# A change to a kernel

A Trainium2 kernel in Tile. Each change is traced through the code before it is run; then its result is given, and at the end why.

## The inputs

From the reference program:

~~~python
kernel_name = 'mk_conv_seq_d2_conv_nchw256_82dc86'
~~~

The reference program's inputs, by name, type and shape:

~~~text
x: float32 [2, 256, 64, 64]
L0_conv_conv_w: float32 [64, 256, 3, 3]
L0_conv_conv_b: float32 [64]
L0_conv_bn_gamma: float32 [64]
L0_conv_bn_beta: float32 [64]
L0_conv_bn_mean: float32 [64]
L0_conv_bn_var: float32 [64]
L0_conv_prelu_w: float32 [1]
L1_conv_g_w: float32 [128, 256]
L1_conv_g_b: float32 [128]
L1_conv_theta_w: float32 [128, 256]
L1_conv_theta_b: float32 [128]
L1_conv_phi_w: float32 [128, 256]
L1_conv_phi_b: float32 [128]
L1_conv_wf_w: float32 [1, 256]
L1_conv_wf_b: float32 [1]
L1_conv_wz_w: float32 [256, 128]
L1_conv_wz_b: float32 [256]
L1_conv_bn_gamma: float32 [256]
L1_conv_bn_beta: float32 [256]
L1_conv_bn_mean: float32 [256]
L1_conv_bn_var: float32 [256]
~~~

## The kernel

This version passes the check below. Parts that the changes do not touch are left out, as marked.

~~~python
from contextlib import ExitStack
import concourse.bass as bass
from concourse import mybir
from concourse.bass import ds, ts
from concourse.masks import make_identity
from concourse._compat import with_exitstack
F32 = mybir.dt.float32
BF16 = mybir.dt.bfloat16
I32 = mybir.dt.int32
U32 = mybir.dt.uint32
I16 = mybir.dt.int16
AF = mybir.ActivationFunctionType
# ... lines 13 to 16 left out
P = 128
HW = 64
N = HW * HW
CB = 512
NCB = N // CB
NT = N // P
CT = 2
CR = 64
CI = 128
G = 2
# ... lines 27 to 29 left out
UN = 2 * CB
NU = N // UN
# ... lines 32 to 35 left out
CG = CI + 3
# ... lines 37 to 40 left out
PARTS = [(0, 17), (17, 33), (33, 49), (49, 64)]
# ... lines 42 to 60 left out
        self.cost, self.fn, self.rank, self.lat, self.tie = cost, fn, rank, lat, tie
        self.take, self.free = take, free
# ... lines 63 to 65 left out
        self.after = after
# ... lines 67 to 74 left out
class Plan:
    LAG, OWN = 0.2, 0.06
    def __init__(self):
        self.free = {e: 0.0 for e in "PDAGS"}
        self.open = {e: [] for e in "PDAGS"}
        self.count, self.now, self.left = 0, 0.0, 0
    def task(self, cost, fn, rank=0, after=(), lat=0.0, take=None, free=None, **engines):
        self.count += 1
        t = Task(cost, fn, rank, tuple(after), lat, take, free, self.count)
        self.left += 1
        for d in t.after:
            if d.end is None:
                d.users.append(t)
                t.waits += 1
        if not t.waits:
            self.offer(t)
        return t
# ... lines 92 to 94 left out
    def let_go(self, t, after):
        t.after = tuple(after)
        for d in t.after:
            if d.end is None:
                d.users.append(t)
# ... lines 100 to 103 left out
    def offer(self, t):
        for e in t.cost:
# ... lines 106 to 108 left out
            self.open[e].append(t)
    def begin(self, t, e):
        at = max(t.ready[e], self.free[e])
        if t.take:
            r = t.take.ring
            if len(r.holds) >= r.n:
                f = r.holds[-r.n].freed
                if f is None:
                    return None
                at = max(at, f + self.LAG)
        return at
    def pick(self, e):
        best = None
        for t in self.open[e]:
            at = self.begin(t, e)
# ... lines 124 to 130 left out
    def run(self, until=lambda: False):
        while self.left and not until():
# ... lines 133 to 141 left out
            if t.take:
                t.take.ring.holds.append(t.take)
# ... lines 144 to 155 left out
def sparse_path(ctx: ExitStack, tc, a, out, rows_i):
# ... lines 157 to 161 left out
    one = ctx.enter_context(tc.tile_pool(name="one", bufs=1))
    room = ctx.enter_context(tc.tile_pool(name="room", bufs=1))
    work = ctx.enter_context(tc.tile_pool(name="work", bufs=2))
    small = ctx.enter_context(tc.tile_pool(name="small", bufs=1))
    dram = ctx.enter_context(tc.tile_pool(name="dram", bufs=1, space=DRAM))
    ps_sim = ctx.enter_context(tc.tile_pool(name="ps_sim", bufs=3, space=PSUM))
# ... lines 168 to 176 left out
    xs = []
    for b in range(B):
        x_sb = xpool.tile([P, CT, N], F32, name=f"x_{b}")
        xv = x[b].rearrange("(k p) n -> p k n", p=P)
        for r0, r1 in PARTS:
            for kc in range(CT):
                cols = ds(r0 * HW, (r1 - r0) * HW)
                nc.sync.dma_start(out=x_sb[:, kc, cols], in_=xv[:, kc, cols])
        xs.append(x_sb)
# ... lines 186 to 195 left out
    tp = room.tile([P, 4, CT * P], F32, name="tp", tag="S6")
# ... lines 197 to 220 left out
        nc.tensor.matmul(pw[:, 0, CT : CT + 1], lhsT=wb[:, 0], rhs=vci[:, 0:1], start=True, stop=False)
        nc.tensor.matmul(pw[:, 0, CT : CT + 1], lhsT=wb[:, 1], rhs=vci[:, 1:2], start=False, stop=True)
        nc.vector.tensor_copy(gw_sb[:, :, CI], pw[:, 0, 0:CT])
        nc.vector.tensor_copy(gw_sb[:, :, CI + 1], pw[:, 0, 0:CT])
        nc.vector.tensor_copy(gw_sb[:, :, CI + 2], pw[:, 1, 0:CT])
        nc.vector.tensor_add(gb_sb[:, CI : CI + 1], pw[:, 0, CT : CT + 1], vci[:, 4:5])
        nc.vector.memset(gb_sb[:, CI + 1 : CG], 0.0)
    def weight_biases():
        pc = ps_av.tile([P, CG], F32, name="pc", tag="av")
# ... lines 230 to 236 stand in the diff
        return j // 2 if j % 2 == h else NCB // 2 + j // 2
    us = wu[:, CT * 9 :].rearrange("p (d k y) o -> p d k y o", d=2, k=CT)
    w5 = w_sb.rearrange("p k (y x) o -> p k y x o", x=3)
    def tap_sums():
        for kc in range(CT):
            u, v = us[:, 0, kc], us[:, 1, kc]
            nc.vector.tensor_add(v, w5[:, kc, :, 0], w5[:, kc, :, 2])
            nc.vector.tensor_add(u, v, w5[:, kc, :, 1])
# ... lines 245 to 249 left out
    def pair_of(b, j):
        if j not in vs[b]:
            vs[b][j] = room.tile([P, CT, HW, HH], F32, name=f"v{j}_{b}", tag=f"S{j}")
        return vs[b][j]
    def combine(b, part, on, rank, after):
        r0, r1 = PARTS[part]
        engine = {"D": nc.vector, "G": nc.gpsimd}[on]
        xe = xs[b].rearrange("p k (h w d) -> p k h w d", w=HH, d=2)[:, :, r0:r1]
        x0, x1 = xe[:, :, :, :, 0], xe[:, :, :, :, 1]
        def outer(j, kc):
            v = pair_of(b, j)[:, kc, r0:r1]
# ... lines 261 to 265 left out
        def inner(j, kc):
            v = pair_of(b, j)[:, kc, r0:r1]
# ... lines 268 to 271 left out
        done = {}
        for j, fn, cost in ((0, outer, (0.87, 1.37)), (3, outer, (0.87, 1.37)), (1, inner, (0.67, 1.05)), (2, inner, (0.67, 1.05))):
            for kc in range(CT):
                c = {on: cost[on == "G"]}
                done[j, kc] = plan.task(c, lambda fn=fn, j=j, kc=kc: fn(j, kc), rank, after(kc))
        return done
    def conv(b, parts, rank, ready):
        got_e = {}
        def e_of():
            if not got_e:
                got_e[0] = room.tile([P, NCB, CB], F32, name=f"e_{b}", tag=f"S{4 + b}")
            return got_e[0]
        R = CB // HW
        all_pe, there, copied = [], [], []
        d = {}
        def taps_of(jp, g, n, j, dy):
# ... lines 288 to 290 left out
            for kc in range(CT):
                for h in range(2):
                    r = R * (2 * jp + h)
                    r0, r1 = max(r, 1 - dy), min(r + R, HW + 1 - dy)
                    nc.tensor.matmul(
                        d[jp, g][ts(h, CR), n, (r0 - r) * HH : (r1 - r) * HH],
                        lhsT=taps(j, kc, dy),
                        rhs=v[:, kc, r0 + dy - 1 : r1 + dy - 1],
# ... lines 299 to 305 left out
        def outer(jp):
            c, ps = d[jp, "c"], d[jp, "out"]
            y = d[jp, "y"] = work.tile([P, R * HH, 2], F32, name=f"y_{b}_{jp}", tag="wb")
            nc.vector.scalar_tensor_tensor(y[:, :, 0], ps[:, 0], s0, c[:, 0], ALU.mult, ALU.add)
            nc.vector.scalar_tensor_tensor(y[:, :, 1], ps[:, 1], ns0, c[:, 0], ALU.mult, ALU.add)
        def into_e(jp):
# ... lines 312 to 316 left out
            nc.vector.tensor_scalar(t, y, 0.0, prelu, ALU.min, ALU.mult)
# ... lines 318 to 320 left out
        for jp in range(NCB // 2):
# ... lines 322 to 325 left out
            for g, js in order:
                h = holds[g] = ring_av.hold()
                for n, j in enumerate(js):
                    for dy in (1, 0, 2):
                        after = [ready, *(parts[jp][j, kc] for kc in range(CT))] if dy == 1 else []
                        if n or dy != 1 or g == order[1][0]:
                            after.append(t)
# ... lines 333 to 336 left out
                        all_pe.append(t)
                ends[g] = t
            hc, hy = ring_y.hold(), ring_b.hold()
            t = plan.task({"A": 1.05}, lambda jp=jp: scaled(jp), rank - 30, [ends["in"], ready], take=hc, free=[holds["in"]])
            t = plan.task({"D": 0.96}, lambda jp=jp: outer(jp), rank - 30, [t, ends["out"]], take=hy, free=[holds["out"]])
            t = plan.task({"D": 2.05}, lambda jp=jp: into_e(jp), rank - 30, [t], free=[hc, hy])
            there.append(t)
            copied.append([plan.task({"S": 0.1}, lambda jp=jp, h=h: across(jp, h), rank - 30, [t], lat=2.6) for h in range(2)])
        return e_of, all_pe, there, copied
    def thresholds(b, e_of, there, rank):
        et = dram.tile([N, CR], F32, name=f"et_{b}")
# ... lines 348 to 356 left out
        def copied(jp):
            es = d[jp, "es"] = work.tile([P, 2, 4, CR], F32, name=f"es_{b}_{jp}", tag="wa")
            nc.scalar.copy(es, d[jp, "ps"][:, :, :, 0:CR])
# ... lines 360 to 366 left out
        def limits(jp):
# ... lines 368 to 373 left out
            nc.vector.tensor_scalar(thr, c, 1.0 - SLACK_REL, -1.0 - SLACK, ALU.mult, ALU.add)
            nc.vector.tensor_scalar_mul(both["nthr"][:, ts(jp, 8)], thr, -1.0)
            lim = both["lim"][:, ts(jp, 8)]
            nc.vector.tensor_scalar(lim, c, 1.5 * SLACK_REL, 1.0 + 1.5 * SLACK, ALU.mult, ALU.add)
        limited, saved = [], []
        for jp in range(NCB // 2):
            hs, hy, hb = ring_sim.hold(), ring_y.hold(), ring_b.hold()
            t = plan.task({"P": 0.5}, lambda jp=jp: turned(jp), rank, [there[jp]], take=hs)
            t = plan.task({"A": 0.6}, lambda jp=jp: copied(jp), rank, [t], take=hy, free=[hs])
            v = plan.task({"G": 1.1}, lambda jp=jp: squared(jp), rank, [t], take=hb)
            u = plan.task({"D": 1.2}, lambda jp=jp: limits(jp), rank, [v], free=[hb])
            limited.append(u)
            saved.append(plan.task({"S": 0.2}, lambda jp=jp: stored(jp), rank, [t, v], lat=2.6, free=[hy]))
        return et, both, limited, saved
    def unit(b, e, name, lhs, q):
        ps = ps_sim.tile([P, UN], F32, name=f"{name}_{b}_{q}", tag="sim")
# ... lines 390 to 392 left out
    def survey(b, e_of, both, there, copied, limited, accs, rank, ready):
        d, got_s = {}, {}
        def shared():
            if not got_s:
                got_s["over"] = small.tile([P, NT, NU], F32, name=f"over_{b}", tag="over")
# ... lines 398 to 407 left out
        def pair_product(i, q):
            e = e_of()
            ps = ps_sim.tile([P, UN], F32, name=f"sv{i}_{b}_{q}", tag="sim")
            for h in range(2):
                part = ts(h, CR)
                nc.tensor.matmul(
                    ps[:, ts(h, CB)],
                    lhsT=e[part, slot((i + h) // 4, h), ts((i + h) % 4, P)],
                    rhs=e[part, slot(2 * q + 1, h)],
# ... lines 417 to 420 left out
        def columns(e, i, q, acc, first):
            cols = ds(0 if i < 8 * q else CB, UN if i < 8 * q else CB)
            if e == "A":
                nc.scalar.copy(acc[:, cols], d[i, q][:, cols])
            elif first:
# ... lines 426 to 438 left out
        def turned(q, g, acc):
            ps = d["turn", q, g] = ps_av.tile([P, 4, P], F32, name=f"ct_{b}_{q}_{g}", tag="av")
            for k in range(4):
                nc.tensor.transpose(ps[:, k], acc[:, ts(4 * g + k, P)], ident)
        def column_top(q, g):
            nc.vector.tensor_reduce(got_s["col"][:, ds(8 * q + 4 * g, 4)], d["turn", q, g], AX.X, ALU.max)
        rest, turns, pes, chain = [first], {}, [], {}
# ... lines 446 to 450 left out
        def product_task(i, q, fn, h):
            t = plan.task({"P": 0.87}, fn, next_rank(), [there[q], there[i // 8], *copied[i // 8], *copied[q], first] + pes[-1:], take=h)
            pes.append(t)
            return t
        def columns_task(t, i, q, acc):
            r, half = rank + n / 100.0, i >= 8 * q
            if i == 0:
                cost = {"D": 0.66, "A": 0.6} if half else {"D": 1.22, "A": 1.02}
                before = [first] + turns.get(q - len(accs), [])
                u = plan.task(cost, lambda e: columns(e, i, q, acc, True), r, [t, *before])
# ... lines 461 to 464 left out
        def turn_task(q, g, acc):
            h = ring_av.hold()
            t = plan.task({"P": 0.5}, lambda: turned(q, g, acc), rank - 1, [chain[q]], take=h)
            turns.setdefault(q, []).append(t)
            rest.append(plan.task({"D": 0.7}, lambda: column_top(q, g), rank - 1, [t], free=[h]))
        for q in range(NU):
            acc = accs[q % len(accs)]
            for i in range(8 * q):
# ... lines 473 to 475 left out
                rest.append(
                    plan.task({"A": 1.28}, lambda i=i, q=q: rows_over(i, q), rank + n / 100.0, [u, limited[i // 8]], free=[h])
# ... lines 478 to 480 left out
            for i in range(8 * q, 8 * q + 4):
# ... lines 482 to 484 left out
                rest.append(
                    plan.task(
                        {"D": 1.25, "A": 1.28}, lambda e, i=i, q=q: own_row(e, i, q), rank + n / 100.0, [u, limited[i // 8]],
# ... lines 488 to 491 left out
            for i in range(8 * q + 4, 8 * q + 8, 2):
                h = ring_sim.hold()
                t = product_task(i, q, lambda i=i, q=q: pair_product(i, q), h)
                for k in (i, i + 1):
                    u = plan.task(
                        {"D": 0.73, "A": 0.78}, lambda e, k=k, q=q: own_row(e, k, q), rank + n / 100.0,
                        [t if k == i else u, limited[i // 8]], free=[h] if k > i else [],
                    )
                    rest.append(u)
# ... lines 501 to 512 left out
        return plan.task({"D": 1.85}, listing, rank - 1, rest + limited), lambda: got_s["flag"], pes
    def listed(b, et, flag_of, saved, flagged, got, rank, free_mask, free_ec):
# ... lines 515 to 521 left out
        def places():
            flag, pp = flag_of(), d["pp"]
            keep = d["keep"] = small.tile([NT, P], BF16, name=f"keep_{b}", tag="keep")
            nc.vector.tensor_scalar(keep, pp[0:NT, 2], -1.0, 2.0, ALU.mult, ALU.add)
            run = small.tile([P, NT], F32, name=f"run_{b}", tag="run")
            nc.vector.tensor_tensor_scan(run, onesq[:, 0:NT], pp[:, 1, 0:NT], 0.0, ALU.mult, ALU.add)
# ... lines 528 to 536 left out
            nc.vector.scalar_tensor_tensor(lo, hi, -float(P), pos, ALU.mult, ALU.add)
            off = small.tile([P, NT], F32, name=f"off_{b}", tag="off")
            nc.vector.tensor_scalar(off, flag, -float(2 * N), float(2 * N), ALU.mult, ALU.add)
# ... lines 540 to 545 left out
                ALU.is_equal,
            )
            val = d["val"] = small.tile([P, NT, 3, KB], BF16, name=f"val_{b}", tag="val")
            nc.vector.tensor_mul(val[:, :, 0], ohh, iota[:, 0:NT, None].to_broadcast([P, NT, KB]))
            nc.vector.tensor_scalar(val[:, :, 1], ohh, lane, None, ALU.mult)
            nc.vector.tensor_copy(val[:, :, 2], ohh)
            d["ohl"] = one.tile([P, 2, NT // 8, P], BF16, name=f"ohl_{b}", tag="top")
        def keep_out():
            kd = d["kd"] = dram.tile([1, N], BF16, name=f"kd_{b}")
            nc.sync.dma_start(out=kd.rearrange("o (t p) -> (o t) p", p=P), in_=d["keep"])
        def keep_in():
            if b == 0:
                mask = room.tile([P, N], BF16, name=f"mask_{b}", tag="S6")
            else:
                mask = one.tile([P, N], BF16, name=f"mask_{b}", tag="wu")
            nc.sync.dma_start(out=mask, in_=d["kd"].to_broadcast((P, N)))
            got["mask"] = mask
        def low_places(g):
            nc.vector.tensor_tensor(
                d["ohl"][:, g % 2],
                iota[:, None, :].to_broadcast([P, NT // 8, P]),
                d["lo"][:, ts(g, NT // 8), None].to_broadcast([P, NT // 8, P]),
                ALU.is_equal,
            )
        def numbers(g):
# ... lines 571 to 577 left out
        def indices():
# ... lines 579 to 581 left out
            nc.vector.scalar_tensor_tensor(row, lst[:, 0], float(P), lst[:, 1], ALU.mult, ALU.add)
# ... lines 583 to 589 left out
        def fetch_x(k):
            at = bass.IndirectOffsetOnAxis(ap=d["idx"][:, k : k + 1], axis=0)
            nc.gpsimd.indirect_dma_start(
# ... lines 593 to 596 left out
                element_offset=b * N * CT * P,
            )
        def twice():
            nc.scalar.copy(d["eb"][:, :, 1], d["eb"][:, :, 0])
# ... lines 601 to 604 left out
        def e_columns():
            ec = got["ec"] = one.tile([P, KB, P], F32, name=f"ec_{b}", tag="ec")
            nc.scalar.copy(ec, d["pe"])
        def x_scaled(k):
            got["xb"] = xbs[:, b]
            nc.scalar.mul(xbs[:, b, k], xbs[:, b, k], d["lst"][:, 2, k : k + 1])
        T = plan.task
        h, hj, hb, he = ring_av.hold(), ring_av.hold(), ring_b.hold(), ring_av.hold()
        t = T({"P": 0.9}, counts, rank, [flagged], take=h)
        pl = T({"D": 3.0}, places, rank, [t], free=[h])
        k_out = T({"S": 0.1}, keep_out, rank, [pl], lat=2.4)
        masked = T({"S": 0.1}, keep_in, rank, [k_out, *free_mask], lat=6.0)
        mms = []
        for g in range(8):
            t = T({"D": 0.68}, lambda g=g: low_places(g), rank, [pl] + mms[g - 2 : g - 1])
            mms.append(T({"P": 0.15}, lambda g=g: numbers(g), rank, [t] + mms[-1:], take=None if g else hj))
        ix = T({"D": 0.5}, indices, rank, [mms[-1]], free=[hj])
        fe = [T({"G": 1.28}, lambda k=k: fetch_e(k), rank, [ix, *saved], lat=2.6, take=None if k else hb) for k in range(KB)]
        fx = [T({"G": 1.28}, lambda k=k: fetch_x(k), rank, [fe[-1], flagged], lat=2.8) for k in range(KB)]
        t = T({"A": 0.45}, twice, rank, fe)
        t = T({"P": 0.5}, turned, rank, [t], take=he, free=[hb])
# ... lines 626 to 640 stand in the diff
        def product(k, q):
            d[k, q] = unit(b, e_of(), f"rw{k}", lambda h: got["ec"][ts(h, CR), k], q)
        def copied(k, q):
            if k not in zs:
                zs[k] = room.tile([P, N], F32, name=f"z_{b}_{k}", tag=f"S{k or 4 * b}")
            if "mq" not in d:
                d["mq"] = one.tile([P, KB, NU * 8], F32, name=f"mq_{b}", tag="mq")
                d["m8"] = small.tile([P, KB, 8], F32, name=f"m8_{b}", tag="m8")
            nc.scalar.copy(zs[k][:, ts(q, UN)], d.pop((k, q)))
        def top(k, q):
            nc.vector.max(d["mq"][:, k, ts(q, 8)], zs[k][:, ts(q, UN)])
        def threshold(k):
# ... lines 653 to 657 left out
            nc.vector.tensor_tensor_scan(cs, onesq[:, 0:8], z8, -1.0, ALU.mult, ALU.add)
# ... lines 659 to 663 left out
            nc.vector.scalar_tensor_tensor(nb, tau, -1.0, m8[:, k, 0:1], ALU.mult, ALU.subtract)
            nbs[k] = nb
        def relu(e, k, q):
            z = zs[k][:, ts(q, UN)]
            if e == "A":
# ... lines 669 to 671 left out
        done, pes = {}, []
        for k in range(KB):
            tops = []
            for q in range(NU):
                r = rank + (k * NU + q) / 100.0
                h = ring_sim.hold()
                t = plan.task({"P": 0.87}, lambda k=k, q=q: product(k, q), r, [ecs], take=h)
                pes.append(t)
                t = plan.task({"A": 1.02}, lambda k=k, q=q: copied(k, q), r, [t, *free_z(k)], free=[h])
                tops.append(plan.task({"D": 1.23}, lambda k=k, q=q: top(k, q), r, [t]))
            t = plan.task({"D": 1.4}, lambda k=k: threshold(k), rank - 0.2, tops)
# ... lines 683 to 690 stand in the diff
            nc.tensor.matmul(
                pss[j, ct], lhsT=got["xb"][:, k, ts(ct, P)], rhs=got["zs"][k][:, ts(j, CB)],
                start=(k == 0), stop=(k == KB - 1),
            )
        def into(j, ct):
            dst = xs[b][:, ct, ts(j, CB)]
# ... lines 697 to 702 stand in the diff
                    after = [done[k, j // 2], xb_ready[k]] + ([t] if k else [])
                    t = plan.task(
                        {"P": 0.87}, lambda j=j, ct=ct, k=k: product(j, ct, k), rank + (2 * j + ct) / 100.0, after,
                        take=None if k else h,
                    )
                    pes.append(t)
                last[j, ct] = plan.task({"D": 0.75}, lambda j=j, ct=ct: into(j, ct), rank, [t, halves[j // 2, ct]], free=[h])
        return last, pes
    def project(b, ga_of, last, rank):
        projected, d = {}, {}
        def product(m0, m1):
            ps = d[m0] = ps_av.tile([P, 3, CG], F32, name=f"g_{b}_{m0}", tag="av")
            for m in range(m0, m1):
                for kc in range(CT):
                    nc.tensor.matmul(
                        ps[:, m - m0], lhsT=xs[b][:, kc, ts(m, P)], rhs=gw_sb[:, kc, :],
# ... lines 719 to 724 left out
        for m0 in range(0, NT, 3):
            m1 = min(m0 + 3, NT)
            h = ring_av.hold()
            after = [last[j, ct] for j in range(m0 // 4, (m1 - 1) // 4 + 1) for ct in range(CT)]
            t = plan.task({"P": 0.44 * (m1 - m0)}, lambda m0=m0, m1=m1: product(m0, m1), rank, after, take=h)
            t = plan.task({"D": 0.57}, lambda m0=m0, m1=m1: out_of(m0, m1), rank, [t], free=[h])
            for m in range(m0, m1):
                projected[m] = t
        return projected
    def project_in(b, ga, m0, m1):
        ps = ps_sim.tile([P, 2, CB], F32, name=f"g_{b}_{m0}", tag="sim")
        pv = ps[:, :, 0 : 3 * CG].rearrange("p d (m c) -> p d m c", c=CG)
        for m in range(m0, m1):
            for kc in range(CT):
                nc.tensor.matmul(
                    pv[:, (m - m0) // 3, (m - m0) % 3], lhsT=xs[b][:, kc, ts(m, P)], rhs=gw_sb[:, kc, :],
                    start=(kc == 0), stop=(kc == CT - 1),
                )
        def out_of():
            if m1 - m0 < 6:
                nc.vector.tensor_add(
                    ga[:, m0:m1], pv[:, 0, 0 : m1 - m0], gb_sb[:, None, :].to_broadcast([P, m1 - m0, CG])
                )
            else:
                nc.vector.tensor_add(
                    ga[:, m0:m1].rearrange("p (d m) c -> p d m c", d=2), pv,
# ... lines 751 to 753 left out
    def as_row(name, column, t0, nt, rank, after):
# ... lines 755 to 759 left out
        def copied():
            row = work.tile([NT, P], F32, name=f"row_{name}_{t0}", tag="wb")
            nc.scalar.copy(row[0:nt], d["pt"][0:nt])
# ... lines 763 to 767 left out
        t = plan.task({"A": 0.25}, copied, rank, [t], take=hr, free=[h])
        return rd, plan.task({"S": 0.1}, stored, rank, [t], lat=2.2, free=[hr])
    def spread(name, column, dst, t0, nt, rank, after):
        rd, t = as_row(name, column, t0, nt, rank, after)
        def go():
            nc.sync.dma_start(out=dst()[:, ds(t0 * P, nt * P)], in_=rd.to_broadcast((P, nt * P)))
        return plan.task({"S": 0.1}, go, rank, [t], lat=2.27 + nt * 0.1)
    def finish(b, cols, scaled, engine, rank, after, free):
# ... lines 776 to 780 left out
        def product(ct):
            if ct == 0:
                d["z"] = ps_sim.tile([P, CT, CB], F32, name=f"pz_{b}_{cols.start}", tag="sim")
            nc.tensor.matmul(d["z"][:, ct], lhsT=wz_sb[:, ts(ct, P)], rhs=d["y"], start=True, stop=True)
        def last(ct):
            xc = xs[b][:, ct, cols]
            nc.vector.scalar_tensor_tensor(xc, d["z"][:, ct], s1[:, ct : ct + 1], xc, ALU.mult, ALU.add)
        def out_of(ct):
            nc.sync.dma_start(out=ov[:, ct, cols], in_=xs[b][:, ct, cols])
# ... lines 790 to 792 left out
        for ct in range(CT):
            last_one = ct == CT - 1
            t = plan.task({"P": 0.92}, lambda ct=ct: product(ct), rank, [t], take=None if ct else hz, free=[hy] if last_one else [])
            ps.append(t)
        for ct in range(CT):
            t = plan.task({"D": 0.75}, lambda ct=ct: last(ct), rank, [ps[ct]], free=[hz] if ct == CT - 1 else [])
            plan.task({"S": 0.05}, lambda ct=ct: out_of(ct), 50, [t])
    class Ranked:
        def __init__(self, b, ga, R, at):
            self.b, self.ga, self.R, self.at, self.junk = b, ga, R, at, None
            self.key = None if ga is None else ga[:, 0:R, CI + 1]
            self.on_act = []
        def keys(self):
            b, R, ga = self.b, self.R, self.ga
            t = small.tile([P, 4, R], F32, name=f"keys_{b}", tag="keys")
            bs = ga[:, 0:R, CI]
            nc.vector.tensor_mul(t[:, 0], bs, bs)
            nc.vector.tensor_scalar(t[:, 0], t[:, 0], TINY * TINY, 2.0 * TINY, ALU.is_lt, ALU.mult)
# ... lines 811 to 820 left out
            self.kb = self.at("kb", [P, R * P], F32)
            self.cnt = small.tile([P, R, 5], F32, name=f"cnt_{b}", tag=f"cnt{b}")
            nc.vector.memset(self.cnt, 0.0)
            self.rank = small.tile([P, R], U32, name=f"rank_{b}", tag=f"rank{b}")
            self.sg = dram.tile([R * P, CI + 2], F32, name=f"sg_{b}")
            self.tb = dram.tile([R * P + 1, CS], F32, name=f"tb_{b}")
        def first(self):
            zero = work.tile([1, CS], F32, name=f"zero_{self.b}", tag="wb")
            nc.gpsimd.memset(zero, 0.0)
# ... lines 830 to 837 stand in the diff
            n = self.R * P
            for d, (c0, c1) in enumerate(((0, t * P), (t * P, n))):
                if c0 == c1:
                    continue
                if on_act:
                    nc.scalar.activation(
                        self.junk[:, 0, c0:c1], kb[:, c0:c1], AF.Sign, scale=STEEP,
                        bias=self.bound[:, d, t : t + 1], accum_out=cnt[:, t, 3 + d : 4 + d],
                    )
                else:
                    nc.vector.tensor_scalar(
                        self.junk[:, 1, c0:c1], kb[:, c0:c1], self.key[:, t : t + 1], None,
                        (ALU.is_ge, ALU.is_gt)[d], ALU.add, accum_out=cnt[:, t, d : d + 1],
                    )
            if on_act:
                self.on_act.append(t)
        def made(self):
            if self.junk is None:
                self.junk = self.at("junk", [P, 2, self.R * P], BF16)
        def ties(self, t):
            self.made()
            nc.vector.scalar_tensor_tensor(
                self.junk[:, 1, ts(t, P)], self.kb[:, ts(t, P)], self.key[:, t : t + 1], low,
                ALU.is_equal, ALU.mult, accum_out=self.cnt[:, t, 2:3],
            )
        def place(self, t0):
# ... lines 864 to 867 left out
            cnt = self.cnt[:, ds(t0, 4)]
# ... lines 869 to 871 left out
            nc.vector.scalar_tensor_tensor(self.rank[:, ds(t0, 4)], rk[:, 1], 0.5, rk[:, 0], ALU.mult, ALU.add)
        def scatter(self, t):
# ... lines 874 to 876 left out
            rows = nc.gpsimd.indirect_dma_start(
                out=self.sg,
                out_offset=bass.IndirectOffsetOnAxis(ap=self.rank[:, t : t + 1], axis=0),
                in_=self.ga[:, t, 0 : CI + 2],
# ... lines 881 to 906 left out
        def before(self):
# ... lines 908 to 923 left out
        def segments(self, i, a):
            oh = self.oh[i] = work.tile([P, CB], F32, name=f"oh_{self.b}_{i}", tag="wb")
            nc.vector.tensor_scalar(oh, a, self.lim[:, 0:1], None, ALU.is_gt)
            nc.vector.scalar_tensor_tensor(oh, a, self.lim[:, 1:2], oh, ALU.is_le, ALU.mult)
# ... lines 928 to 952 left out
        def taken(self, i, rank, rest=None):
            b, mine, d = self.b, range(4 * i, 4 * i + 4), {}
            def scaled_sums(t):
                rt = self.r[:, t % TH]
                nc.vector.scalar_tensor_tensor(
                    rt[:, 0:CI], rt[:, 0:CI], self.a[:, 0, t : t + 1], rt[:, CI + 1 : CS], ALU.mult, ALU.add
# ... lines 959 to 963 left out
            def scaled(yT):
                ps = d["ps"].rearrange("p t c -> p (t c)")
                if rest is None:
                    nc.scalar.activation(yT, ps, AF.Identity, scale=1.0 / N)
                else:
                    nc.vector.scalar_tensor_tensor(yT, ps, 1.0 / N, rest(i), ALU.mult, ALU.add)
# ... lines 970 to 976 left out
            after = [u] + ([self.then["rests"][i // 2]] if rest else [])
            finish(b, ds(i * CB, CB), scaled, "A" if rest is None else "D", rank, after, h)
        def fetch_task(self, t, rank, after):
            self.fetched[t] = plan.task({"G": 1.27}, lambda: self.fetch(t), rank, after, lat=4.14)
        def begin(self, rank, after, ranked, chained, then, room):
            self.chained, self.then = chained, then
            k = plan.task({"D": 1.65}, self.keys, rank, after)
            hz = ring_b.hold()
            plan.task({"G": 0.2}, self.first, rank, [k], lat=2.3, take=hz, free=[hz])
            sp = spread(f"k{self.b}", lambda: self.key, lambda: self.kb, 0, self.R, rank, [k])
            n = self.R * P
            self.places_done, self.ranked, places = [], [], []
            for t in range(self.R):
                r = ranked + t / 100.0
                u = plan.task(
                    {"D": 0.25 + 0.00107 * n, "A": 0.66 + 0.00083 * n}, lambda e, t=t: self.above(t, e == "A"), r, [sp, *room]
                )
                self.ranked.append(u)
                places += [u, plan.task({"D": 0.36}, lambda t=t: self.ties(t), r + 0.02, [sp, *room])]
                if t % 4 == 3:
                    pl = plan.task({"D": 0.6}, lambda t=t: self.place(t - 3), ranked - 0.7, places)
                    for i in range(t - 3, t + 1):
                        self.places_done.append(plan.task({"G": 1.28}, lambda i=i: self.scatter(i), ranked, [pl], lat=2.3))
                    places = []
            self.chain()
        def chain(self):
# ... lines 1003 to 1011 left out
            po = plan.task({"P": 0.5}, self.before, rk, [t], take=h0)
            stored = []
            for h in range(H):
                t = plan.task({"D": 4.45}, lambda h=h: self.raised(h), rk, [po], free=[h0] if h == H - 1 else [])
                stored.append(plan.task({"S": 0.1}, lambda h=h: self.stored(h), rk, [t], lat=4.14))
            ks = []
            for i in range(NT // 4):
                ab, loaded, let = self.then["ab"](i)
# ... lines 1020 to 1022 left out
                s = plan.task({"D": 1.29}, lambda i=i, ab=ab: self.segments(i, ab()), rk + 0.3, [lims] + loaded + ([s] if i else []), take=ho, free=let)
                pk = plan.task({"P": 1.2}, lambda i=i: self.places(i), rk, [s] + ([pk] if i % 2 else []), take=None if i % 2 else hk, free=[ho])
                if i % 2:
                    ks.append(plan.task({"D": 1.0}, lambda i=i: self.counts(i // 2), rk + 0.2, [pk], free=[hk]))
# ... lines 1027 to 1029 left out
            for i in range(NT // 4):
                self.taken(i, rk, self.then["rest"])
    T = plan.task
    got = [{}, {}]
    def there_at(us):
        return T({"S": 0.0}, lambda: None, -100, [], lat=us)
# ... lines 1036 to 1073 left out
    def part_of_0(part):
        after = lambda kc: [x_there[0][2 * part + kc]]
        done = combine(0, part, "D", -60 + part, after)
        return done
    parts0 = [part_of_0(0)]
    summed = T({"D": 2.7}, tap_sums, -60, [parts0[0][3, 1]])
    for j in (1, 2):
        parts0[0][j, 0] = T({"D": 0.0}, lambda: None, -60, [parts0[0][j, 0], summed])
    ready0 = T({"D": 1.3}, scales, -60, [parts0[0][2, 1]])
    parts0 += [part_of_0(part) for part in range(1, len(PARTS))]
    ready = T({"D": 1.2}, constants, -58, [ready0])
    no_wait = T({"D": 0.0}, lambda: None, -100, [])
    w = T({"D": 2.2}, weights, -40, [ready, there_at(30.0)])
    hw = ring_av.hold()
    w = T({"P": 1.5}, weight_products, -40, [w], take=hw, free=[hw])
    hw = ring_av.hold()
    weighed = T({"P": 1.0}, weight_biases, -40, [w], take=hw, free=[hw])
    e0_of, conv0, there0, copied0 = conv(0, parts0, -30, no_wait)
    et0, both0, limited0, saved0 = thresholds(0, e0_of, there0, -31)
    parts1 = []
    for part in range(len(PARTS)):
        parts1.append(combine(1, part, "G", -30, lambda kc, part=part: [x_there[1][2 * part + kc], *conv0]))
    accs0 = [xbs[:, d].rearrange("p k c -> p (k c)") for d in range(B)]
    flagged0, flag0, sv0 = survey(0, e0_of, both0, there0, copied0, limited0, accs0, -24, ready)
    ecs0, xb0, masked0, ohl0 = listed(0, et0, flag0, saved0, flagged0, got[0], LS, [weighed], [])
# ... lines 1099 to 1108 stand in the diff
            ga0.append(room.tile([P, NT, CG], F32, name="ga_0", tag="S6"))
            r0.ga, r0.key = ga0[0], ga0[0][:, 0:NT, CI + 1]
# ... lines 1111 to 1121 stand in the diff
        def tile(name, shape, dtype):
            tag = rooms[b][name]
            return (room if tag[0] == "S" else one).tile(shape, dtype, name=f"{name}_{b}", tag=tag)
# ... lines 1125 to 1131 stand in the diff
    def a_of_0(i):
        hold = ring_a.hold()
        def go():
            blocks[i] = one.tile([P, CB], F32, name=f"ab_0_{i}", tag=("ec", "top")[i % 2])
            nc.sync.dma_start(out=blocks[i], in_=row0[:, ts(i, CB)].to_broadcast((P, CB)))
        t = plan.task({"S": 0.1}, go, CH0, [row0_there, *rw1] + blocks_on[-1:], lat=4.5, take=hold)
# ... lines 1138 to 1144 stand in the diff
        if not ga1:
            ga1.append(room.tile([P, NT, CG], F32, name="ga_1", tag="S4"))
            r1.ga, r1.key = ga1[0], ga1[0][:, 0:NR, CI + 1]
        return project_in(1, ga1[0], m0, min(m0 + 6, NT))
    projected = {}
    for m0 in range(0, NT, 6):
        early = m0 < 17
        rank = P1 if early else P2
        h, d = ring_sim.hold(), {}
        def product(m0=m0, d=d):
            d["out"] = project1(m0)
        after = attended if m0 == 0 else [projected[m0 - 1]]
        t = plan.task({"P": 0.37 * 2 * (min(m0 + 6, NT) - m0)}, product, rank, after, take=h)
        t = plan.task({"D": 0.9}, lambda d=d: d["out"](), rank, [t], free=[h])
        for m in range(m0, min(m0 + 6, NT)):
            projected[m] = t
    ab1 = []
    def ab1_of(m=None):
        if not ab1:
            ab1.append(room.tile([P, N], F32, name="ab_1", tag="S1"))
        return ab1[0]
    spread1 = [
        spread("a1", lambda: ga1[0][:, :, CI + 2], ab1_of, 8 * q, 8, SP1, [projected[8 * q + 7]]) for q in range(NU)
# ... lines 1168 to 1170 left out
    def pair_f(q, m):
        if not f:
            f.append(room.tile([P, 4, UN], F32, name="f", tag="S2"))
        fm, am, bm = f[0][:, m % 4, :], ab1[0][:, ts(q, UN)], ga1[0][:, m, CI : CI + 1]
        nc.scalar.activation(fm, am, AF.Relu, bias=bm)
    pys = {}
    def pair_py(q, m):
        if m == NR:
            pys[q] = ps_sim.tile([P, UN], F32, name=f"py_{q}", tag="sim")
# ... lines 1180 to 1187 left out
    def pair_rest(q):
        if not rests:
            rests.append(room.tile([P, N], F32, name="rest", tag="S5"))
        nc.scalar.activation(rests[0][:, ts(q, UN)], pys[q], AF.Identity, scale=1.0 / N)
    rest_tasks = []
    prev = []
    for q in range(NU):
        hq = ring_sim.hold()
        for m in range(NR, NT):
# ... lines 1197 to 1204 stand in the diff
            "ab": lambda i: (lambda: ab1[0][:, ts(i, CB)], [spread1[i // 2], turn1], []),
            "rest": lambda i: rests[0][:, ts(i, CB)],
            "rests": rest_tasks,
        },
        attended,
    )
    plan.run()
    pf = ps_av.tile([1, B * (1 + KB)], F32, name="pf", tag="av")
    nc.tensor.matmul(
# ... lines 1214 to 1233 left out
):
# ... lines 1235 to 1238 left out
    one = ctx.enter_context(tc.tile_pool(name="one", bufs=1))
    big = ctx.enter_context(tc.tile_pool(name="big", bufs=4))
    work = ctx.enter_context(tc.tile_pool(name="work", bufs=2))
    small = ctx.enter_context(tc.tile_pool(name="small", bufs=3))
    ps_sim = ctx.enter_context(tc.tile_pool(name="ps_sim", bufs=2, space=PSUM))
# ... lines 1244 to 1265 left out
    xs = []
    for b in range(B):
        x_sb = xpool.tile([P, CT, N], F32, name=f"x_{b}", tag="x")
        xv = x[b].rearrange("(k p) n -> p k n", p=P)
        for q in range(4):
            for kc in range(CT):
                nc.sync.dma_start(out=x_sb[:, kc, ts(q, N // 4)], in_=xv[:, kc, ts(q, N // 4)])
        xs.append(x_sb)
# ... lines 1274 to 1277 left out
    invk = const.tile([P, G, 8], F32, name="invk")
# ... lines 1279 to 1315 left out
    def conv(b):
        x4 = xs[b].rearrange("p k (h w) -> p k h w", w=HW)
        e = one.tile([P, N], F32, name=f"e_{b}", tag="e")
        R = CB // HW
        taps = [(1, 1)] + [(dy, dx) for dy in range(3) for dx in range(3) if (dy, dx) != (1, 1)]
        for j in range(NCB):
# ... lines 1322 to 1324 left out
            for i, (kc, dy, dx) in enumerate(steps):
                r0, r1 = max(R * j, 1 - dy), min(R * j + R, HW + 1 - dy)
                c0, c1 = max(0, 1 - dx), min(HW, HW + 1 - dx)
                nc.tensor.matmul(
                    p3[:, r0 - R * j : r1 - R * j, c0:c1],
                    lhsT=w_sb[:, kc, 3 * dy + dx].rearrange("p d o -> p (d o)"),
                    rhs=x4[:, kc, r0 + dy - 1 : r1 + dy - 1, c0 + dx - 1 : c1 + dx - 1],
# ... lines 1332 to 1337 left out
            nc.vector.tensor_scalar(t, y, 0.0, prelu, ALU.min, ALU.mult)
            nc.vector.scalar_tensor_tensor(e[:, ts(j, CB)], y, 0.0, t, ALU.max, ALU.add)
        return e
    def transposed(b):
        xT = one.tile([P, NT, CT * P], F32, name=f"xT_{b}", tag="xT")
        for i in range(0, NT, 2):
            ps = ps_av.tile([P, 2, CT, P], F32, name=f"tr_{b}_{i}", tag="av")
            for d in range(2):
                for kc in range(CT):
                    nc.tensor.transpose(ps[:, d, kc, :], xs[b][:, kc, ts(i + d, P)], ident)
            nc.scalar.copy(
# ... lines 1349 to 1352 left out
    def similarity(b, e, i, copy):
        s = big.tile([P, N], F32, name=f"s_{b}_{i}", tag="big")
        for q in range(N // (2 * CB)):
            ps = ps_sim.tile([P, 2 * CB], F32, name=f"si_{b}_{i}_{q}", tag="sim")
            for h in range(2):
                nc.tensor.matmul(
                    ps[:, ts(h, CB)],
                    lhsT=e[h * CR : (h + 1) * CR, ts(i, P)],
                    rhs=e[h * CR : (h + 1) * CR, ds(2 * q * CB + h * CB, CB)],
# ... lines 1362 to 1364 left out
            copy(s[:, ts(q, 2 * CB)], ps)
        return s
    def threshold(b, g, z, m8):
        z8 = small.tile([P, G, 8], F32, name=f"z8_{b}_{g}", tag="z8")
        cs = small.tile([P, G, 8], F32, name=f"cs_{b}_{g}", tag="cs")
        for t in range(G):
            nc.vector.tensor_scalar(z8[:, t, :], m8[:, t, :], m8[:, t, 0:1], None, ALU.subtract)
        for t in range(G):
            nc.vector.tensor_tensor_scan(cs[:, t, :], ones, z8[:, t, :], -1.0, ALU.mult, ALU.add)
        nc.vector.tensor_mul(cs, cs, invk)
        tau = small.tile([P, G], F32, name=f"tau_{b}_{g}", tag="tau")
        nc.vector.tensor_reduce(tau, cs, AX.X, ALU.max)
        ntau = small.tile([P, G], F32, name=f"ntau_{b}_{g}", tag="ntau")
        nc.vector.tensor_scalar_mul(ntau, tau, -1.0)
        more = small.tile([P, G], F32, name=f"more_{b}_{g}", tag="more")
        nc.vector.tensor_tensor(more, z8[:, :, 7], tau, ALU.is_gt)
        pf = ps_fl.tile([1, G], F32, name=f"pf_{b}_{g}", tag="fl")
# ... lines 1382 to 1386 left out
        n = nc.values_load(
            rows_i[0:1, 0:1],
            min_val=0,
            max_val=P * G,
# ... lines 1391 to 1395 left out
    def search(b, g, z, ntau):
        lo = small.tile([P, G], F32, name=f"lo_{b}_{g}", tag="lo", bufs=1)
        hi = small.tile([P, G], F32, name=f"hi_{b}_{g}", tag="hi", bufs=1)
        ja = big.tile([P, N], F32, name=f"ja_{b}_{g}", tag="big")
        jb = big.tile([P, N], F32, name=f"jb_{b}_{g}", tag="big")
        nc.vector.memset(lo, -1.0)
        nc.vector.memset(hi, 0.0)
        def tangent(at, root, f, tag):
            nat = small.tile([P, G], F32, name=f"nat{tag}_{b}_{g}", tag="nat", bufs=1)
            cnt = small.tile([P, G], F32, name=f"cnt{tag}_{b}_{g}", tag="cnt", bufs=1)
            nc.vector.tensor_scalar_mul(nat, at, -1.0)
            for t in range(G):
# ... lines 1408 to 1414 left out
            nc.vector.scalar_tensor_tensor(root, f, 1.0, cnt, ALU.subtract, ALU.mult)
            nc.vector.tensor_add(root, root, at)
        f = small.tile([P, G], F32, name=f"f_{b}_{g}", tag="f", bufs=1)
        mid = small.tile([P, G], F32, name=f"mid_{b}_{g}", tag="mid", bufs=1)
        root = small.tile([P, G], F32, name=f"root_{b}_{g}", tag="root", bufs=1)
        with tc.For_i(0, HALVINGS, 1):
# ... lines 1421 to 1424 left out
            nc.vector.tensor_scalar(f, f, 1.0, 4.0, ALU.is_ge, ALU.mult)
# ... lines 1426 to 1429 left out
    def attend(b, xT, g, p, steps):
        for c in steps:
            ct, j = c % CT, c // CT
            ps = ps_av.tile([P, CB], F32, name=f"av_{b}_{g}_{c}", tag="av")
            for t in range(G):
                nc.tensor.matmul(
                    ps,
                    lhsT=xT[:, g * G + t, ts(ct, P)],
                    rhs=p[t][:, ts(j, CB)],
                    start=(t == 0),
                    stop=(t == G - 1),
                )
            dst = xs[b][:, ct, ts(j, CB)]
            nc.vector.tensor_add(dst, ps, dst)
    def layer0(b):
        e = conv(b)
        xT = transposed(b)
        last = None
        for g in range(NT // G + 1):
            if last is not None:
                z, ntau = last
                for t in range(G):
                    nc.scalar.activation(z[t], z[t], AF.Relu, bias=ntau[:, t : t + 1])
            if g < NT // G:
                m8 = small.tile([P, G, 8], F32, name=f"m8_{b}_{g}", tag="m8")
                nm = small.tile([P, G], F32, name=f"nm_{b}_{g}", tag="nm")
                new = []
                for t in range(G):
                    copy = nc.vector.tensor_copy if t == 0 else nc.scalar.copy
                    new.append(similarity(b, e, g * G + t, copy))
                    if last is not None:
                        attend(b, xT, g - 1, z, range(4 * t, 4 * t + 4))
                    nc.vector.max(m8[:, t, :], new[t])
                nc.vector.tensor_scalar_mul(nm, m8[:, :, 0], -1.0)
                for t in range(G):
                    nc.scalar.activation(new[t], new[t], AF.Identity, bias=nm[:, t : t + 1])
                if last is not None:
                    attend(b, xT, g - 1, z, range(8, 16))
                ntau = threshold(b, g, new, m8)
                last = new, ntau
            else:
                attend(b, xT, g - 1, z, range(16))
    def layer1(b):
        x_sb = xs[b]
        ov = out[b].rearrange("(k p) n -> p k n", p=P)
        ga = one.tile([P, NT, CI + 1], F32, name=f"ga_{b}", tag="xT")
        ab = one.tile([P, N], F32, name=f"ab_{b}", tag="e")
        for j in range(NCB):
# ... lines 1478 to 1482 left out
            nc.scalar.copy(ab[:, ts(j, CB)], ps)
        for m in range(NT):
# ... lines 1485 to 1493 left out
            nc.vector.tensor_add(ga[:, m, :], ps[:, 0 : CI + 1], gb_sb)
        QB = 2 * CB
        for q in range(N // QB):
            py = ps_sim.tile([P, QB], F32, name=f"py_{b}_{q}", tag="sim")
            for m in range(NT):
                if m % 4 == 0:
                    f = big.tile([P, 4, QB], F32, name=f"f_{b}_{q}_{m}", tag="big")
                bm = ga[:, m, CI : CI + 1]
                if m % 2 == 0:
                    nc.scalar.activation(f[:, m % 4, :], ab[:, ts(q, QB)], AF.Relu, bias=bm)
                else:
                    nc.vector.tensor_scalar(f[:, m % 4, :], ab[:, ts(q, QB)], bm, 0.0, ALU.add, ALU.max)
                for h in range(2):
                    nc.tensor.matmul(
                        py[:, ts(h, CB)],
                        lhsT=ga[:, m, 0:CI],
# ... lines 1510 to 1513 left out
            for h in range(2):
                yT = work.tile([P, CB], F32, name=f"yT_{b}_{q}_{h}", tag="wa")
                nc.scalar.activation(yT, py[:, ts(h, CB)], AF.Identity, scale=1.0 / N)
                for ct in range(CT):
                    pz = ps_av.tile([P, CB], F32, name=f"pz_{b}_{q}_{h}_{ct}", tag="av")
                    nc.tensor.matmul(pz, lhsT=wz_sb[:, ts(ct, P)], rhs=yT, start=True, stop=True)
                    w = work.tile([P, CB], F32, name=f"w_{b}_{q}_{h}_{ct}", tag="wb")
                    nc.scalar.activation(
                        w, pz, AF.Identity, bias=b1[:, ct : ct + 1], scale=s1[:, ct : ct + 1]
                    )
                    cols = ds(q * QB + h * CB, CB)
                    nc.vector.tensor_add(x_sb[:, ct, cols], w, x_sb[:, ct, cols])
# ... lines 1526 to 1566 left out
~~~

## The check

Each version is built for the chip and then run in the instruction-level simulator with its race detector on. The run must end, and the outputs must be finite and agree with the reference within bounds. A version can fail by a data race, a semaphore race, a deadlock, NaN or inf, wrong values, a read of memory that it has not written, or a refusal by the build. The simulator fills memory that was never written with NaN and refuses most reads of bytes that still belong to an earlier tile. Tile gives a tile its slot at its first write; tiles of one tag take their slots in the order in which the code first writes them, while other ready work may be reordered; a deadlock over slots is found when the kernel is built. The race detector takes semaphore waits and drains, with what follows from them, as order. Queue order serves between TensorE's matmuls and transposes, except in the row-tile case below; on another engine it does not order a compute instruction's write after an earlier compute instruction's read, whatever the distance. It also counts as data races, when nothing orders them, two engines on one PSUM bank and 32-partition quadrant, reads included; two matmuls from different row tiles of one tiling mode into one bank and quadrant; and two Pool instructions in which different Q7 cores both read or both write the same 16 partitions, the cores being counted from each operand's start partition. A wait on an engine's compute instruction covers its earlier compute instructions. Most reads of SBUF or PSUM bytes last written under another tensor's name are refused, padding included.

## Change 1, to the kernel above

~~~diff
--- before.py
+++ after.py
@@ -230,7 +230,7 @@
         for kc in range(CT):
             nc.tensor.matmul(pc, lhsT=wc[:, kc], rhs=gw_sb[:, kc], start=(kc == 0), stop=(kc == CT - 1))
         nc.vector.tensor_sub(gb_sb, gb_sb, pc)
-    DB, CV1, LS, RW0, SV1, RW1, A0, G0, A1, R0, K0, CH0, R1, K1, CH1, P1, P2, SP1, PY, PF = 13.5, 11.59, -11.38, -21.22, -11.5, -7.77, 14.5, -12.16, -19.33, 14.33, -0.92, -6.33, -24.95, -6.8, -0.35, -15.83, -22.49, -13.59, 6.76, -7.17
+    DB, CV1, LS, RW0, SV1, RW1, A0, G0, A1, R0, K0, CH0, R1, K1, CH1, P1, P2, SP1, PY, PF = -6.44, 6.58, -17.08, -17.85, -12.37, -28.89, 2.07, -12.43, -29.38, -19.38, 0.59, -0.1, -12.42, -4.09, 7.06, -16.56, -12.6, 4.39, 8.74, -6.48
     plan = Plan()
     ring_sim, ring_av, ring_y, ring_b = Ring(3), Ring(2), Ring(2), Ring(2)
     def slot(j, h):
@@ -626,15 +626,6 @@
         ecs = T({"A": 0.6}, e_columns, rank, [t, *free_ec], free=[he])
         xbs_ready = [T({"A": 0.5}, lambda k=k: x_scaled(k), rank + 5, [fx[k]]) for k in range(KB)]
         return ecs, xbs_ready, masked, mms
-    def doubled(b, got, masked, raw, rank):
-        def part(ct, q):
-            xq = xs[b][:, ct, ts(q, UN)]
-            nc.gpsimd.tensor_tensor(out=xq, in0=xq, in1=got["mask"][:, ts(q, UN)], op=ALU.mult)
-        return {
-            (q, ct): plan.task({"G": 2.15}, lambda ct=ct, q=q: part(ct, q), rank, [masked, *raw])
-            for q in range(NU)
-            for ct in range(CT)
-        }
     def rows(b, e_of, got, ecs, rank, free_z):
         d, nbs = {}, {}
         zs = got["zs"] = {}
@@ -683,8 +674,17 @@
             for q in range(NU):
                 done[k, q] = plan.task({"A": 1.16, "D": 0.8}, lambda e, k=k, q=q: relu(e, k, q), rank - 0.1, [t])
         return done, pes
-    def attend(b, got, done, halves, xb_ready, rank):
-        pss, last = {}, {}
+    def attend(b, got, done, masked, xb_ready, rank, doubling):
+        pss, last, halves = {}, {}, {}
+        def part(q, ct):
+            tick = small.tile([P, 4], F32, name=f"tick_{b}_{q}_{ct}", tag="tick")
+            if q:
+                nc.gpsimd.tensor_copy(tick[:, 0:1], xs[b][:, ct, ds(2 * (q - 1) * CB, 1)])
+            elif ct == 0:
+                for z in got["zs"].values():
+                    nc.gpsimd.tensor_copy(tick, z[:, 0:N:UN])
+            xq = xs[b][:, ct, ts(q, UN)]
+            nc.gpsimd.tensor_tensor(out=xq, in0=xq, in1=got["mask"][:, ts(q, UN)], op=ALU.mult)
         def product(j, ct, k):
             if k == 0:
                 pss[j, ct] = ps_av.tile([P, CB], F32, name=f"av_{b}_{j}_{ct}", tag="av")
@@ -697,6 +697,12 @@
             nc.vector.scalar_tensor_tensor(dst, pss.pop((j, ct)), b1[:, ct : ct + 1], dst, ALU.add, ALU.add)
         pes = []
         for j in range(NCB):
+            if j % 2 == 0:
+                for ct in range(CT):
+                    before = [last[j - 2, ct]] if j else done.values()
+                    halves[j // 2, ct] = plan.task(
+                        {"G": 2.3 if j or ct else 2.8}, lambda q=j // 2, ct=ct: part(q, ct), doubling, [masked, *before]
+                    )
             for ct in range(CT):
                 h = ring_av.hold()
                 for k in range(KB):
@@ -830,8 +836,8 @@
             nc.sync.dma_start(out=self.tb[0:1], in_=zero)
         def turn(self):
             self.a = small.tile([P, 2, NT], F32, name=f"a_{self.b}", tag=f"a{self.b}")
-            nc.vector.tensor_copy(self.a[:, 0], self.ga[:, :, CI + 2])
-            nc.vector.tensor_scalar_mul(self.a[:, 1], self.a[:, 0], -1.0)
+            nc.scalar.copy(self.a[:, 0], self.ga[:, :, CI + 2])
+            nc.scalar.mul(self.a[:, 1], self.ga[:, :, CI + 2], -1.0)
         def above(self, t, on_act):
             self.made()
             kb, cnt = self.kb, self.cnt
@@ -1099,10 +1105,9 @@
     e1_of, conv1, there1, copied1 = conv(1, parts1, CV1, no_wait)
     et1, both1, limited1, saved1 = thresholds(1, e1_of, there1, -26)
     done0, rw0 = rows(0, e0_of, got[0], ecs0, RW0, lambda k: conv1)
-    halves0 = doubled(0, got[0], masked0, list(done0.values()), DB)
     flagged1, flag1, sv1 = survey(1, e1_of, both1, there1, copied1, limited1, accs0[1:], SV1, flagged0)
     ecs1, xb1, masked1, ohl1 = listed(1, et1, flag1, saved1, flagged1, got[1], LS, conv1, rw0)
-    last0, at0 = attend(0, got[0], done0, halves0, xb0, A0)
+    last0, at0 = attend(0, got[0], done0, masked0, xb0, A0, DB)
     ga0 = []
     def ga0_of():
         if not ga0:
@@ -1111,11 +1116,10 @@
         return ga0[0]
     projected0 = project(0, ga0_of, last0, G0)
     done1, rw1 = rows(1, e1_of, got[1], ecs1, RW1, lambda k: at0 if k else rw0 + sv0)
-    halves1 = doubled(1, got[1], masked1, list(done1.values()), DB + 1)
-    last1, at1 = attend(1, got[1], done1, halves1, xb1, A1)
+    last1, at1 = attend(1, got[1], done1, masked1, xb1, A1, DB + 1)
     attended = list(last1.values()) + at1
     rooms = [
-        {"kb": "S0", "tab0": "S0", "tab1": "S6", "r": "S0", "junk": "S5"},
+        {"kb": "S0", "tab0": "S0", "tab1": "S6", "r": "S0", "junk": "S3"},
         {"kb": "wu", "tab0": "S3", "r": "S3", "junk": "xb"},
     ]
     def at(b):
@@ -1125,7 +1129,7 @@
         return tile
     r0 = Ranked(0, None, NT, at(0))
     all0 = list(dict.fromkeys(projected0.values()))
-    turn0 = T({"D": 0.3}, r0.turn, R0, all0)
+    turn0 = T({"A": 0.5}, r0.turn, R0, all0)
     row0, row0_there = as_row("a0", lambda: ga0[0][:, :, CI + 2], 0, NT, R0 + 1, all0)
     ring_a = Ring(2)
     blocks = {}
@@ -1138,7 +1142,7 @@
         blocks_on.append(t)
         return lambda: blocks[i], [t], [hold]
     blocks_on = []
-    r0.begin(R0, [turn0], K0, CH0, {"ab": a_of_0, "rest": None}, rw1)
+    r0.begin(R0, [turn0], K0, CH0, {"ab": a_of_0, "rest": None}, conv1)
     ga1 = []
     r1 = Ranked(1, None, NR, at(1))
     def project1(m0):
@@ -1197,8 +1201,8 @@
             t = plan.task({"A": 1.14}, lambda q=q, m=m: pair_f(q, m), PF, [spread1[q], projected[m]] + prev[-4:-3])
             u = plan.task({"P": 1.9}, lambda q=q, m=m: pair_py(q, m), PY, [t] + ([] if m == NR else [u]), take=hq if m == NR else None)
             prev.append(u)
-        rest_tasks.append(plan.task({"A": 0.95}, lambda q=q: pair_rest(q), PF - 1, [u, *r0.ranked], free=[hq]))
-    turn1 = plan.task({"D": 0.3}, r1.turn, R1 + 3, [projected[NT - 1]])
+        rest_tasks.append(plan.task({"A": 0.95}, lambda q=q: pair_rest(q), PF - 1, [u], free=[hq]))
+    turn1 = plan.task({"A": 0.5}, r1.turn, R1 + 3, [projected[NT - 1]])
     r1.begin(
         R1, [projected[NR - 1]], K1, CH1,
         {
~~~

### Trace

1. The diff, hunk by hunk.
 - Twenty rank constants change, for example `DB` 13.5 to -6.44, `A0` 14.5 to 2.07, `G0` -12.16 to -12.43, `K0` -0.92 to 0.59.
 - `doubled` is removed. Its Pool multiplies waited in the plan on `masked` and all of `done`.
 - `attend` gains `part(q, ct)`: a `tick` tile [P, 4], Pool copies into it, then the same multiply on `xs` and the mask.
 - Task (q, ct) now waits on `last[2q-2, ct]` when q > 0, otherwise on every relu.
 - `turn` moves from Vector to Scalar, and its two tasks move to "A".
 - The callers drop `halves0` and `halves1`. r0's junk moves from S5 to S3, and its room gate becomes `conv1`.
 - `pair_rest` loses `*r0.ranked`.

2. Are the operands of `part` legal? `z[:, 0:N:UN]` with N = 4096 and UN = 1024 gives columns 0, 1024, 2048 and 3072, which are four values for `tick` [P, 4]. For q = 1, 2, 3 the single column is 0, 1024, 2048, the first column of blocks j = 0, 2, 4. All of it is in SBUF on Pool, and every operand spans 128 partitions from 0, so each Q7 core keeps its own 16 partitions. `tick` is never read. At q = 0, ct = 1 it gets no write and so claims no slot. The data is 16 bytes per partition.

3. Who writes the tick sources? `relu` writes z, and `copied` writes it before that; `before` contains all of `done.values()` for j = 0. For q = 1 the column comes from `into(0, ct)`, and the task waits on `last[0, ct]`. Tile sees the reads and adds the waits. These are real waits: Pool stalls at tick q until Vector has finished `into(2q-2, ct)`.

4. The `turn` hunk. `self.a[:, 1]` is now made from `ga[:, :, CI + 2]` directly, with the same values. Scalar may read and write SBUF, and the input was produced by the projection out of PSUM. Both halves of `a` are written before use, since `turn` stays in the waits of its users. This closes.

5. S5 and `pair_rest`. S5 now holds `e_1` and then `rest`. The last reads of `e_1` are in the survey and rows of batch 1. `pair_py` follows `projected[m]`, which starts from `attended`, and that follows `done1` and so the rows products. Dropping `r0.ranked` exposes nothing in S5.

6. S3 and r0's junk. S3 holds `v3_0`, `v3_1`, then junk. The z tag is `f"S{k or 4 * b}"`; KB is in left-out lines, so whether a z lands in S3 is not shown. r1 later puts `tab0` and `r` in S3, and no printed task edge puts that after `r0.ranked`. Only the plan's order does, and Tile would turn it into a slot wait. This stays possible but undecided.

7. The mask of batch 0. `keep_in` makes `room.tile([P, N], BF16, ..., tag="S6")`, and `ga0_of` makes `ga_0` with `tag="S6"` in a pool of bufs=1. The first write of `ga_0` therefore waits until every reader of `mask_0` has finished. Those readers are the eight `part(q, ct)` multiplies. Question: can the last two, q = 3, run while that write is waiting?

8. Before the change the multiplies needed only `mask_0` and their own `xs` block. They read nothing that the attention outputs produce for another block, so Pool could drain all eight while `ga_0` waited. The change adds a chain: `part(3, ct)` waits on `last[4, ct]`, and its tick reads column 2048 that `into(4, ct)` wrote. `into(4, ct)` needs a PSUM tile `av_0_4_ct` of tag "av".

9. What else holds "av"? `project` takes `g_0_0`, `g_0_3`, ... from `ps_av`, tag "av". `ring_av` is `Ring(2)`. Three `ps_sim` tiles of [P, 1024] fp32 use six banks, and the Trainium skill's PSUM page gives eight banks of 2 KiB, so two av slots remain. `out_of` frees a g tile by writing it into `ga_0`.

10. When are the first projections written? m0 = 0 waits for `last[j, ct]` with j = 0 only. m0 = 3 covers m = 3 to 5, so j = 0 and 1. m0 = 6 covers j = 1 and 2. None waits for halves 2 or 3. Their rank is `G0` = -12.43 against `A0` = 2.07 for attention. Low ranks run first by the file's own use: -60 for the first work, 50 for the output stores. The lines of `pick` are left out, so this direction is inferred.

11. The trips by hand. `part(0, 0)` and `part(0, 1)` run, then `into(0, *)` and `into(1, *)`. Now `g_0_0` and `g_0_3` are eligible. `part(1, ct)` follows `last[0, ct]` at 2.3 each. Products for j = 2 may fill at most two av holds, which come free once `part(1, *)` is done. The next holds go to the better rank, the projections. Block 4 also needs blocks 2 and 3 through the two-hold ring. So `g_0_0` and `g_0_3` precede `av_0_4_*` in the order of the av tag.

12. The closed loop. `g_0_0` sits in one av slot, since its `out_of` needs S6. `g_0_3` comes to sit in the other for the same reason. `av_0_4_0` has no slot, so `into(4, 0)` cannot run, so `part(3, 0)` cannot run, so `mask_0` keeps S6. First writes of one tag keep their order, so no later av tile can pass.

13. Batch 1 for comparison. `mask_1` is in "wu", and `kb` of r1 takes "wu" after `projected[NR - 1]`, which starts from `attended` and so from all of `last1`. All its multiplies are over by then; that side closes.

14. Weighing. Operands, sources, `turn` and S5 close. The S3 reuse hangs on plan order. The heaviest fault is the S6 cycle through `tick`, the mask and the two av slots; it depends on projections of the first blocks being issued before block 4 of the attention, which ranks and edges favour strongly. The forecast is a slot deadlock found at the build, with the hidden lines of `pick` as the main doubt.

Verdict before the run: it deadlocks (chance of passing: 33 in 100).

### Result

The version deadlocked.

~~~text
DeadlockException: Deadlock detected!
Tile ga_0_1794 (needed by I-1795, InstTensorTensor from kernel.py::728) is waiting for a slot of tag 'S6' of pool 'room' (bufs=1); all of that tag's slots are held by mask_0_1469.
Tile sv5_1_2_1810 (needed by I-1811, InstMatmult from kernel.py::391) is waiting for a slot of tag 'sim' of pool 'ps_sim' (bufs=3); all of that tag's slots are held by sv2_1_2_1788, sv3_1_2_1797, sv4_1_2_1804.
If the tiles on a line above must be live at the same time, raise bufs= for their tag or give some of them another tag.
  line 1567, in kernel: with tile.TileContext(nc) as tc:
~~~

## Trying a fix

Step 12 found it: `ga_0_1794` waits for S6 under `mask_0_1469`; the `sim` line (`sv5_1_2_1810`) is likely queued behind it. Projections must follow every `part`, before taking an `av` hold. Step 6's S3 reuse lacks an edge likewise: r1's scatters should follow r0's junk writes.

~~~diff
--- before.py
+++ after.py
@@ -714,6 +714,6 @@
                     pes.append(t)
                 last[j, ct] = plan.task({"D": 0.75}, lambda j=j, ct=ct: into(j, ct), rank, [t, halves[j // 2, ct]], free=[h])
-        return last, pes
-    def project(b, ga_of, last, rank):
+        return last, pes, halves
+    def project(b, ga_of, last, halves, rank):
         projected, d = {}, {}
         def product(m0, m1):
@@ -733,4 +733,5 @@
             h = ring_av.hold()
             after = [last[j, ct] for j in range(m0 // 4, (m1 - 1) // 4 + 1) for ct in range(CT)]
+            after += halves.values()
             t = plan.task({"P": 0.44 * (m1 - m0)}, lambda m0=m0, m1=m1: product(m0, m1), rank, after, take=h)
             t = plan.task({"D": 0.57}, lambda m0=m0, m1=m1: out_of(m0, m1), rank, [t], free=[h])
@@ -1003,5 +1004,5 @@
                     pl = plan.task({"D": 0.6}, lambda t=t: self.place(t - 3), ranked - 0.7, places)
                     for i in range(t - 3, t + 1):
-                        self.places_done.append(plan.task({"G": 1.28}, lambda i=i: self.scatter(i), ranked, [pl], lat=2.3))
+                        self.places_done.append(plan.task({"G": 1.28}, lambda i=i: self.scatter(i), ranked, [pl, *self.then.get("placed", [])], lat=2.3))
                     places = []
             self.chain()
@@ -1108,5 +1109,5 @@
     flagged1, flag1, sv1 = survey(1, e1_of, both1, there1, copied1, limited1, accs0[1:], SV1, flagged0)
     ecs1, xb1, masked1, ohl1 = listed(1, et1, flag1, saved1, flagged1, got[1], LS, conv1, rw0)
-    last0, at0 = attend(0, got[0], done0, masked0, xb0, A0, DB)
+    last0, at0, halves0 = attend(0, got[0], done0, masked0, xb0, A0, DB)
     ga0 = []
     def ga0_of():
@@ -1115,7 +1116,7 @@
             r0.ga, r0.key = ga0[0], ga0[0][:, 0:NT, CI + 1]
         return ga0[0]
-    projected0 = project(0, ga0_of, last0, G0)
+    projected0 = project(0, ga0_of, last0, halves0, G0)
     done1, rw1 = rows(1, e1_of, got[1], ecs1, RW1, lambda k: at0 if k else rw0 + sv0)
-    last1, at1 = attend(1, got[1], done1, masked1, xb1, A1, DB + 1)
+    last1, at1, _ = attend(1, got[1], done1, masked1, xb1, A1, DB + 1)
     attended = list(last1.values()) + at1
     rooms = [
@@ -1210,4 +1211,5 @@
             "rest": lambda i: rests[0][:, ts(i, CB)],
             "rests": rest_tasks,
+            "placed": r0.places_done,
         },
         attended,
~~~

Every read of `mask_0` is now issued before a projection takes an av hold or `ga_0` is first written, and `part(3, ct)` needs only attention work issued earlier, so the S6 cycle is gone. No tile grows. The new edges shift the plan's later order, so another single-slot tag could still close a loop among left-out lines; the S3 edge removes one such case. A pass is more likely than not. Chance of passing: 70 in 100.

The patched version passed the check.

The run confirms that the patched version, not run on a chip, builds and passes. Issuing every `part` of batch 0 before its projections cures the S6 fault and gives up their overlap with the attention blocks up to j = 4, since `part(3, ct)` waits on `last[4, ct]`. Separate tags for `mask_0` and `ga_0` would be another place, if SBUF has room for both tiles at once, which the printed lines do not show. The scatter edge was not tested alone; it guesses that left-out lines of `chain` first write r1's `tab0` and `r` after its scatters, so it may be surplus.

## Why change 1 failed

Where a tag has one slot, its next tile is first written only after the last reader of the tile before it; so no such reader may need work held behind that write. That a tile takes its slot at its first write is the check's text. Before the change, the multiplies of batch 0 waited only on `masked` and the relus, so nothing in attention or projection could hold them back. The change makes `part(q, ct)` for q > 0 wait for `last[2q-2, ct]`, a result of the attention. The message does not show which work held behind the write of `ga_0` kept those results away.

On a chip. The build stops while the instructions are being ordered, so no program exists and nothing reaches a chip.

The trace in hindsight. The forecast was right. Steps 7, 8 and 10 decided it. Step 12 is not borne out where it closes the loop through `av_0_4_0` having no slot, with `g_0_3` in the other one: the message lists no tile waiting for `av`, and its second full tag is `sim`. That a projection's PSUM tile stays in an av slot while its `out_of` waits for S6 fits the message, since the waiting add reads such a tile. Step 11's order of av tiles is likewise not shown by any run, and steps 10 and 11 rested on the left-out `pick`. The result settles that the first write of `ga_0` was refused a slot while `mask_0` was still live. Step 6's doubt about S3 stays open for the failing version, whose build stopped. The patched version keeps junk in S3 but adds an edge from r0's scatters to r1's, so its pass does not show whether the reuse needed one.

To carry over. When a change makes the readers of a tile wait for later results, list the next tile of the same single-slot tag. If its first write can be issued before the last of those readers, check that none of them needs work that would be held behind that write.
